# A change to a kernel

A Trainium2 kernel in raw Bass. Each change is traced through the code before it is run; then its result is given, and at the end why.

## The inputs

From the reference program:

~~~python
kernel_name = 'mk_gnn_preln_d4_gnn_r32_31c411'
~~~

The reference program's inputs, by name, type and shape:

~~~text
x: float32 [256, 512]
src: int32 [8192]
dst: int32 [8192]
edge_attr_20: float32 [8192, 20]
edge_attr_3: float32 [8192, 3]
edge_attr_64: float32 [8192, 64]
edge_type_8: int32 [8192]
edge_weight: float32 [8192]
L0_gnn_W: float32 [512, 512]
L0_gnn_b: float32 [512]
L1_gnn_W: float32 [512, 512]
L1_gnn_a_src: float32 [8, 64]
L1_gnn_a_dst: float32 [8, 64]
L1_gnn_et_emb: float32 [8, 8]
L1_gnn_ln_gamma: float32 [512]
L1_gnn_ln_beta: float32 [512]
L2_gnn_W_in2f_s: float32 [128, 128]
L2_gnn_W_in2f_v: float32 [128, 128]
L2_gnn_Wf1: float32 [20, 128]
L2_gnn_bf1: float32 [128]
L2_gnn_Wf2: float32 [128, 768]
L2_gnn_bf2: float32 [768]
L2_gnn_W1_s: float32 [256, 128]
L2_gnn_W1_v: float32 [256, 128]
L2_gnn_W2_s: float32 [128, 128]
L2_gnn_W2_v: float32 [128, 128]
L3_gnn_W1: float32 [1088, 512]
L3_gnn_b1: float32 [512]
L3_gnn_W2: float32 [512, 512]
L3_gnn_b2: float32 [512]
L3_gnn_W3: float32 [1024, 512]
L3_gnn_b3: float32 [512]
L3_gnn_W4: float32 [512, 512]
L3_gnn_b4: float32 [512]
L3_gnn_gamma: float32 [512]
L3_gnn_beta: float32 [512]
~~~

## The kernel

This version passes the check below. Parts that the changes do not touch are left out, as marked.

~~~python
from contextlib import ExitStack
import numpy as np
import concourse.bass as bass
from concourse import mybir
F32 = mybir.dt.float32
F32R = mybir.dt.float32r
BF16 = mybir.dt.bfloat16
I32 = mybir.dt.int32
U8 = mybir.dt.uint8
ALU = mybir.AluOpType
ACT = mybir.ActivationFunctionType
AX = mybir.AxisListType.X
P = 128
N = 256
NH = N // P
E = 8192
C = 512
KC = C // P
T = E // P
G = 4
GE = G * P
NG = T // G
HD = 8
F = 128
RBF = 20
LN_EPS = 1e-5
LOG2 = float(np.log(2.0))
Y0 = float(1.0 / np.sqrt(4.0 * np.pi))
# ... lines 29 to 34 left out
NQ = 16
# ... lines 36 to 42 left out
def gnn_stack(nc, d, out, layers=4):
    with ExitStack() as ctx:
        sems = {}
        def sem(name):
            if name not in sems:
                sems[name] = ctx.enter_context(nc.semaphore(name))
            return sems[name]
        def sb(name, shape, dt=F32):
            return ctx.enter_context(nc.sbuf_tensor(name, shape, dt))
# ... lines 52 to 54 left out
        PS = ctx.enter_context(nc.psum_tensor("PS", [P, 8 * BANK], F32))
        def bank(k, n=1):
            return PS[:, k * BANK:(k + n) * BANK]
        node_row = sb("node_row", [P, N])
        node_col = sb("node_col", [P, NH])
        ident = sb("ident", [P, P])
# ... lines 61 to 68 left out
        X = sb("X", [P, NH, C])
        Hn = sb("Hn", [P, NH, C])
        WN = sb("WN", [P, KC, C])
        LW_32 = under("LW_32", 8 * C, F32)
        HID = sb("HID", [P, 4, 2, GE], F32R)
        LW = LW_32[:].rearrange("p (k c) -> p k c", k=8)
        V = sb("V", [P, 4, C])
        U = sb("U", [P, 3584])
# ... lines 77 to 82 stand in the diff
        rs = sb("rs", [P, 4, NH])
        ST_16 = under("ST_16", 2 * NH * GE)
        ST = sb("ST", [P, 2, NH, GE], F32R)
        DT_16 = under("DT_16", 2 * NH * GE)
        DT = sb("DT", [P, 2, NH, GE], F32R)
# ... lines 88 to 90 left out
        TAB = sb("TAB", [P, 2, 2, NH, C], F32R)
# ... lines 92 to 101 left out
        WEA = sb("WEA", [P, 2, C], F32R)
# ... lines 103 to 105 left out
        EB = sb("EB", [P, 2, GE], F32R)
# ... lines 107 to 110 left out
        part = sb("part", [P, 2 * NH * HD])
# ... lines 112 to 123 left out
        W1sv = sb("W1sv", [P, 2, 2, F])
        W2sv = sb("W2sv", [P, 2, F])
# ... lines 126 to 156 left out
        hT = u(2048, KC, N)
        l1_t = u(2056, NH, C)
# ... lines 159 to 176 left out
        UA = [u(0, 2, C), u(1024, 2, C)]
        l3_buf = {"a": [u(m * GE, GE) for m in range(G)], "b": [u(2048 + k * C, C) for k in range(2)]}
        l2_agg = u(0, NH, 8, F)
        aggT = WN[:].rearrange("p a b -> p (a b)").rearrange("p (a b) -> p a b", a=8)
        SV = u(2048, 4, N)
        s2 = u(3072, 2, N)
        agg3 = u(0, NH, C)
        h3T = WF2_32[:].rearrange("p (a b) -> p a b", a=KC)
# ... lines 185 to 206 left out
        def soft_step(t):
# ... lines 208 to 220 stand in the diff
            if isinstance(g, int) and not 0 <= n < T:
# ... lines 222 to 249 left out
        def _(sp):
# ... lines 251 to 286 left out
                sp.wait_ge(sem("f_ev"), t + 1)
# ... lines 288 to 311 left out
            if layers > 2:
                def filter_load(t):
                    if t >= 4:
                        sp.wait_ge(sem("l2_msg"), t - 3)
# ... lines 316 to 327 left out
                for t in range(T):
                    if t >= 4:
                        filter_load(t)
                    if t == T // 2 and layers > 3:
                        sp.wait_ge(sem("f_w_ps"), (KP + 4) * G)
                        load(sp, LW, d["L3_W1ab"], "L3_W1ab")
                    late = loop_tile(t - 5)
# ... lines 335 to 346 stand in the diff
                for r in (64, 96):
# ... lines 348 to 358 left out
                sp.wait_ge(sem("l3_w2split"), 1)
# ... lines 360 to 368 stand in the diff
                      allow_small_or_imprecise_dtypes=True).then_inc(sem("iotas"), 1)
            pool.iota(node_col[:], [[P, NH]], base=0, channel_multiplier=1,
                      allow_small_or_imprecise_dtypes=True).then_inc(sem("iotas"), 1)
            pool.iota(part[:, 2:3].bitcast(I32), [[0, 1]], base=0, channel_multiplier=1).then_inc(sem("iotas"), 1)
# ... lines 373 to 377 left out
            def onehot_T(dst, row_, b, g):
                for h in range(NH):
# ... lines 380 to 385 stand in the diff
                        pool.wait_ge(sem("l1_hs_ps"), g * G - G)
                    onehot_T(ST, src_row, b, g).then_inc(sem("l1_st"), 1)
# ... lines 388 to 399 left out
                        pool.wait_ge(sem("l2_scat"), g * G - G)
# ... lines 401 to 409 left out
            if layers > 3:
                pool.wait_ge(sem("l1_mg_ps"), 1)
                pool.memset(f(EB[:]), 1.0).then_inc(sem("l3_eb"), 1)
        @block.scalar
        def _(act):
            chain = Chain(act, "act_chain")
            act.preload_act_table_set("natural_log_exp_and_others")
            def rsqrt_guess(tag, v, y):
                act.wait_ge(sem("rsqrt_v"), RSQRT.index(tag) + 1)
# ... lines 419 to 425 stand in the diff
                    act.activation(dst[:, 2 * q:2 * q + 2, :].rearrange("p a b -> p (a b)"), bank(k0 + q),
                                   ACT.Copy).then_inc(sem("turned"), 1)
            act.wait_ge(sem("in_idx_runs"), 16)
            act.activation(idx_bytes[:], idx_runs, ACT.Copy).then_inc(sem("idx_bytes"), 1)
            def sources(t0, t1):
                fl = lambda a: a.rearrange("p a b -> p (a b)")
                for t in range(t0, t1, G):
                    for j in range(t, t + G):
                        last = act.activation(fl(SN16[1][:, j:j + 1]), node_row16[:], ACT.Square,
                                              bias=src_neg[:, T // 2 + j:T // 2 + j + 1])
                    chain(last)
                    act.activation(fl(SN16[1][:, t:t + G]), fl(SN16[1][:, t:t + G]), ACT.Relu, bias=1.0,
                                   scale=-1.0).then_inc(sem("l0_sources"), 1)
# ... lines 439 to 476 left out
                act.activation(stage, filter_bank(t), ACT.Copy, scale=ew[:, t:t + 1]).then_inc(sem("f_ev"), 1)
# ... lines 478 to 483 left out
                act.wait_ge(sem("in_l2_weights"), 80)
# ... lines 485 to 534 left out
            if layers > 2:
# ... lines 536 to 540 left out
                    act.wait_ge(sem("turned_ps"), 2 * TURNS.index("n2") + k + 1)
                    act.activation(hT[:, :, k * P:(k + 1) * P], bank(3 + k).rearrange("p (a b) -> p a b", a=4),
                                   ACT.Copy).then_inc(sem("turned"), 1)
# ... lines 544 to 548 left out
                    act.wait_ge(sem("l2_msg"), t + 1)
                    act.wait_ge(sem("l2_outer"), t + 1)
                    if free:
                        act.wait_ge(sem("l2_scat"), t - 1)
                    act.activation(MSG[:, q, 0], l2_m[:, q, 0:8].rearrange("p a b -> p (a b)"),
                                   ACT.Copy).then_inc(sem("l2_hi"), 1)
                def outer(t, q, free):
# ... lines 556 to 558 left out
                    for k in range(3):
                        last = act.activation(l2_m[:, q, 2 + k], l2_m[:, q, 8], ACT.Copy,
                                              scale=Yv[:, bass.ds(t, 1), k])
# ... lines 562 to 573 left out
                for i in range(1, NG // 2 - 1):
                    group(i, 0, False, False)
# ... lines 576 to 587 stand in the diff
                act.preload_act_table_set("mish")
                transposed("n3", 3, h3T)
# ... lines 590 to 596 stand in the diff
                        act.wait_ge(sem("l3a_ps"), n + 1)
# ... lines 598 to 600 left out
                    else:
                        act.wait_ge(sem("l3b_x"), n + 1)
                        hi, x = MSG[:, j // 2, 0, j % 2 * C:(j % 2 + 1) * C], y
                        if n >= G:
                            act.wait_ge(sem("l3_scat"), n + 1 - G)
# ... lines 606 to 609 left out
                def body(g, p, steps=G, a=True):
                    for kind, n, j in l3_units(g, steps, a):
                        activated(kind, n, j, p)
                body(0, 0)
                body(1, 1)
                for i in range(1, NG // 2):
# ... lines 616 to 637 stand in the diff
                        m = pe.matmul(bank(k0 + h), xT[:, k, h * P:(h + 1) * P], w[:, w0 + k, :],
                                      start=start and k == 0, stop=stop and k == nk - 1)
                return m
# ... lines 641 to 662 left out
                    pe.wait_ge(sem("turned"), 2 * TURNS.index("n0") + 2)
# ... lines 664 to 708 left out
                    pe.wait_ge(sem("f_ev"), t)
                elif t >= 2:
                    pe.wait_ge(sem("f_ev"), t - 1)
# ... lines 712 to 721 left out
            if layers > 1:
# ... lines 723 to 725 left out
                    pe.wait_ge(sem("turned"), 2 * TURNS.index("n1") + q + 1)
# ... lines 727 to 731 left out
                pe.wait_ge(sem("in_l2_weights"), 80)
# ... lines 733 to 793 left out
                pe.wait_ge(sem("f_ev"), KP * G)
# ... lines 795 to 803 left out
                m.then_inc(sem("l1_den"), 1)
# ... lines 805 to 834 left out
# ... lines 835 to 842 stand in the diff
                    m.then_inc(sem("turned_ps"), 1)
                pe.wait_ge(sem("in_l2_weights"), 80)
                pe.wait_ge(sem("f_ev"), KT * G)
                for h in range(NH):
                    pe.wait_ge(sem("turned"), 2 * TURNS.index("n2") + h + 1)
# ... lines 848 to 851 left out
                def gather(t):
# ... lines 853 to 855 left out
                    if t >= 3:
                        pe.wait_ge(sem("l2_msg"), t - 2)
# ... lines 858 to 861 left out
                def scatter(t, g, b, j, start, stop):
# ... lines 863 to 865 left out
                    for h in range(NH):
                        for c in range(2):
# ... lines 868 to 873 stand in the diff
# ... lines 874 to 887 left out
                for i in range(1, NG // 2 - 1):
                    group(i, 0, False, False)
# ... lines 890 to 941 stand in the diff
# ... lines 942 to 951 left out
                def scatter(n, b, j):
                    pe.wait_ge(sem("l3b_lo"), n + 1)
                    first, last = isinstance(n, int) and n == 0, isinstance(n, int) and n == T - 1
                    for h in range(NH):
                        s = slice(j % 2 * C, (j % 2 + 1) * C)
# ... lines 957 to 973 stand in the diff
                        tile = l3_tile(g, m - 2)
                        if tile is not None:
                            if tile[1] == 0:
# ... lines 977 to 1014 stand in the diff
            tt, ts, stt, cp = dve.tensor_tensor, dve.tensor_scalar, dve.scalar_tensor_tensor, dve.tensor_copy
            def split(hi, lo, src):
                chain(cp(hi, src))
# ... lines 1018 to 1052 stand in the diff
                return last
# ... lines 1054 to 1060 left out
            chain(ts(part[:, 5:6].bitcast(I32), part[:, 2:3].bitcast(I32), 3, None, ALU.logical_shift_right))
            chain(cp(part[:, 0:2], part[:, 4:6].bitcast(I32)))
            chain(ts(part[:, 8:8 + NQ], node_row[:, 0:NQ], part[:, 1:2], None, ALU.is_equal))
# ... lines 1064 to 1069 stand in the diff
            chain(cp(dst_col[:], idx_raw[:, 1]))
# ... lines 1071 to 1085 left out
                dve.tensor_reduce(r_v, r_sq, AX, ALU.add).then_inc(sem("rsqrt_v"), 1)
# ... lines 1087 to 1089 left out
                dve.wait_ge(sem("rsqrt_y"), RSQRT.index("r2") + 1)
# ... lines 1091 to 1110 left out
            cp(rs[:, 0], bank(2)[:, 0:2 * NH:2]).then_inc(sem("rsqrt_v"), 1)
            dve.wait_ge(sem("rsqrt_y"), RSQRT.index("deg") + 1)
# ... lines 1113 to 1123 left out
            if layers > 1:
# ... lines 1125 to 1132 left out
                chain(stt(type_factor, bank(7).rearrange("p (t h) -> p t h", t=T), 1.0,
                          ew[:].unsqueeze(2).to_broadcast([P, T, HD]), ALU.add, ALU.mult))
# ... lines 1135 to 1142 stand in the diff
                dve.wait_ge(sem("f_split_hi"), 1)
                tt(WF2[:, 1], raw_f[:, 0], f(WF2[:, 0]), ALU.subtract).then_inc(sem("f_split"), 1)
                tt(BF2[32:33], raw_f[32:33, 1], f(BF2[32:33]), ALU.subtract).then_inc(sem("f_split"), 1)
                def filter_low(g):
                    hi, lo = filter_hid(g)
                    dve.wait_ge(sem("f_hi"), g + 1)
                    tt(lo, soft[g % 2], f(hi), ALU.subtract).then_inc(sem("f_lo"), 1)
# ... lines 1150 to 1269 left out
                tt(L[:], L[:], active, ALU.subtract).then_inc(sem("l1_shift"), 1)
                dve.wait_ge(sem("l1_p"), 1)
                split3(lambda k: P24[:, :, k], L[:], active).then_inc(sem("l1_p24"), 1)
                def message(t, b, j, wait):
# ... lines 1274 to 1278 left out
                    tt(l1_m[:, q].rearrange("p (a b) -> p a b", a=HD), bank(4 + q).rearrange("p (a b) -> p a b", a=HD),
                       p, ALU.mult).then_inc(sem("l1_msg"), 1)
# ... lines 1281 to 1286 stand in the diff
                    for j in range(G):
                        t = g * G + j
                        message(t, b, j, not (begin and j < 2))
                        if not (begin and j == 0):
# ... lines 1291 to 1296 stand in the diff
                    group(i, 0, False, False)
                    group(i, 1, False, False)
                group(NG // 2 - 1, 0, False, False)
# ... lines 1300 to 1321 stand in the diff
                    dve.wait_ge(sem("l2_tab"), h + 1)
                    last = stt(TAB[:, 0, 1, h], bank(5 + h), float(1.0 / np.sqrt(F)), f(TAB[:, 0, 0, h]),
# ... lines 1324 to 1341 left out
                    tt(m[:, 1], m[:, 1], w[:, 1], ALU.mult).then_inc(sem("l2_msg"), 1)
# ... lines 1343 to 1358 left out
                    group(i, 1, False, False)
# ... lines 1360 to 1391 stand in the diff
                raw = u(0, 3, C)
                chain(cp(WEA[:, 0], raw[:, 0]))
# ... lines 1394 to 1397 left out
                def features(g, b):
                    dve.wait_ge(sem("in_ea"), g * 32 + 32)
                    cp(EA[:, b], ea_raw).then_inc(sem("l3_ea_hi"), 1)
# ... lines 1401 to 1405 left out
                        dve.wait_ge(sem("l3a_ps"), g * G - G)
                    features(g, b)
                    onehot_T(ST, src_row, b, g)
                def onehots_D(g, b):
                    onehot_T(DT, dst_row, b, g).then_inc(sem("l3_onehots"), 1)
                def onehots_E(g, b, wait):
                    if wait:
                        dve.wait_ge(sem("l3_scat"), g * G - G)
# ... lines 1414 to 1417 left out
                onehots_D(0, 0)
# ... lines 1419 to 1426 stand in the diff
                    else:
                        c = slice(j % 2 * C, (j % 2 + 1) * C)
# ... lines 1429 to 1431 left out
                    tt(lo, l3_scratch(kind, n, j), f(hi), ALU.subtract).then_inc(sem(f"l3{kind}_lo"), 1)
                def biased(n, j):
                    dve.wait_ge(sem("l3b_ps"), n + 1)
                    tt(l3_scratch("b", n, j), l3_bank("b", n, j), B2[:], ALU.add).then_inc(sem("l3b_x"), 1)
                def body(g, p, nxt=True):
                    early = isinstance(g, int) and g < 2
                    for kind, n, j in l3_units(g, G, True):
                        if kind == "b":
                            biased(n, j)
                            continue
                        if n > LAG:
                            low("b", n - 1 - LAG, (j - 1 - LAG) % G, p)
                        low(kind, n, j, p)
                        if nxt and kind == "a" and j == 0:
                            onehots(g + 1, 1 - p, not (isinstance(g, int) and g == 0))
                        if nxt and kind == "a" and j == 1:
                            onehots_D(g + 1, 1 - p)
                        if kind == "a" and j == G - 1:
                            onehots_E(g, p, not early)
# ... lines 1451 to 1458 left out
                for kind, n, j in l3_units(NG, LAG, False):
# ... lines 1460 to 1487 stand in the diff
    "idx_rows": lambda a: np.stack([a["src"], a["dst"]]),
    "types": lambda a: np.repeat(a["edge_type_8"].reshape(T // NQ, NQ, P).transpose(1, 0, 2).reshape(NQ, E // NQ), HD, axis=0),
# ... lines 1490 to 1498 left out
    "emb": lambda a: np.tile(a["L1_gnn_et_emb"], (NQ, 1)),
# ... lines 1500 to 1534 left out
~~~

## The check

Each version is built for the chip and then run in the instruction-level simulator with its race detector on. The run must end, and the outputs must be finite and agree with the reference within bounds. A version can fail by a data race, a semaphore race, a deadlock, NaN or inf, wrong values, a read of memory that it has not written, or a refusal by the build. The simulator fills memory that was never written with NaN and refuses most reads of bytes that still belong to an earlier tile.

## Change 1, to the kernel above

~~~diff
--- before.py
+++ after.py
@@ -77,6 +77,7 @@
         stats = sb("stats", [P, NH, 6])
         mv = sb("mv", [P, NH, 2])
         mlog2 = sb("mlog2", [P, 1])
+        eps = sb("eps", [P, 1])
         a_col = sb("a_col", [P, 2, KC])
         l2_table = nc.dram_tensor("l2_filter_w", (T, P, C), F32, kind="Internal").ap()
         nt = sb("nt", [P, 2, NH, HD])
@@ -208,13 +209,15 @@
             return (KP + (t - 6) // 8, (t - 6) % 8) if t >= 6 and (t - 6) % 8 < 3 else None
         def low_group(t):
             return KP + t // 8 - 1 if t % 8 == 1 and t > 8 else None
+        turned_bank = (4, 7, 0, 1)
+        V_bank = (3, 4, 7)
         def l2_bank(t):
             return bank((4, 5, 7)[t % 3])
         def hidden_bank(g):
             return bank(7)
-        RSQRT = ("n0", "r2", "deg", "n1", "n1o", "n2", "n3", "n3o")
+        RSQRT = ("n0", "r2", "deg", "n1", "n1o", "n2", "n3", "n3o0", "n3o1")
         NORMS = ("n0", "n1", "n2", "n3")
-        TURNS = ("n0", "n1", "n2", "n3", "n3a", "n3u")
+        TURNS = ("n0", "n1", "n2", "n3")
         LAG = 5
         def l3_tile(g, m):
             n = g * G + m - LAG
@@ -335,12 +338,12 @@
                     if late is not None:
                         filter_store(late)
             if layers > 3:
-                sp.wait_ge(sem("l1_out"), 1)
+                sp.wait_ge(sem("x_done"), 2)
                 load(sp, V[:, 0], row(d["L3_b3"]), "l3_vectors")
                 load(sp, V[:, 1], row(d["L3_b4"]), "l3_vectors")
                 load(sp, V[:, 2], row(d["L3_gamma"]), "l3_vectors")
                 load(sp, V[:, 3], row(d["L3_beta"]), "l3_vectors")
-                sp.wait_ge(sem("l2_out"), 1)
+                sp.wait_ge(sem("l2_ps"), NH)
                 load(sp, WN[:], d["L3_W2"], "L3_W2")
                 for r in range(2):
                     load(sp, u(0, 3, C)[64 * r:64 * r + 64, 0], d["W1c"], "l3_edge_weights")
@@ -360,9 +363,10 @@
                 load(sp, WN[:], d["L3_W4"], "L3_W4")
                 sp.wait_ge(sem("l3_tab_ps"), 2)
                 load(sp, LW, d["L3_W3"], "L3_W3")
-            sp.wait_ge(sem("x_done"), layers)
-            sp.dma_start(out, X[:]).then_inc(sem("out"), 16)
-            sp.wait_ge(sem("out"), 16)
+            for h in range(NH):
+                sp.wait_ge(sem("x_done"), 4 + h)
+                sp.dma_start(out[:, h], X[:, h]).then_inc(sem("out"), 16)
+            sp.wait_ge(sem("out"), 16 * NH)
         @block.gpsimd
         def _(pool):
             pool.iota(node_row[:], [[1, N]], base=0, channel_multiplier=0,
@@ -380,6 +384,11 @@
                     last = pool.tensor_scalar(dst[:, b, h], row_[:, g * GE:(g + 1) * GE], node_col[:, h:h + 1], None,
                                               ALU.is_equal)
                 return last
+            c = 1.0 / float(np.sqrt(2 * F))
+            pool.wait_ge(sem("in_l2_weights"), 80)
+            for w, scale in ((W1sv[:, 0, 0], c * Y0), (W1sv[:, 0, 1], c / float(np.sqrt(3.0))), (W1sv[:, 1, 0], c),
+                             (W1sv[:, 1, 1], c * Y0), (W2sv[:], 1.0 / float(np.sqrt(F)))):
+                pool.tensor_scalar(w, w, scale, None, ALU.mult).then_inc(sem("l2_scaled"), 1)
             if layers > 1:
                 def sources(g, b, wait):
                     if wait:
@@ -419,7 +428,13 @@
                 chain(act.activation(y, v, ACT.Ln))
                 act.activation(y, y, ACT.Exp, scale=-0.5).then_inc(sem("rsqrt_y"), 1)
             def norm(tag):
-                rsqrt_guess(tag, rs[:, 0], rs[:, 1])
+                act.wait_ge(sem("rsqrt_v"), RSQRT.index(tag) + 1)
+                chain(act.activation(rs[:, 1], mv[:, :, 1], ACT.Ln, bias=eps[:, 0:1]))
+                act.activation(rs[:, 1], rs[:, 1], ACT.Exp, scale=-0.5).then_inc(sem("rsqrt_y"), 1)
+            def norm_half(tag, h):
+                act.wait_ge(sem("rsqrt_v"), RSQRT.index(tag) + 1)
+                chain(act.activation(rs[:, 1, h:h + 1], mv[:, h, 1:2], ACT.Ln, bias=eps[:, 0:1]))
+                act.activation(rs[:, 1, h:h + 1], rs[:, 1, h:h + 1], ACT.Exp, scale=-0.5).then_inc(sem("rsqrt_y"), 1)
             def transposed(tag, k0, dst):
                 for q in range(2):
                     act.wait_ge(sem("turned_ps"), 2 * TURNS.index(tag) + q + 1)
@@ -576,12 +591,16 @@
                     group(i, 1, False, False)
                 group(NG // 2 - 1, 0, False, False)
                 group(NG // 2 - 1, 1, False, True)
-                act.wait_ge(sem("l2_aggT_ps"), 1)
+                act.wait_ge(sem("l2_scat"), T)
+                for k in range(2):
+                    act.activation(l2_agg[:, 1, 4 * k:4 * k + 4].rearrange("p a b -> p (a b)"), bank(2 + k),
+                                   ACT.Copy).then_inc(sem("l2_agg_act"), 1)
                 for k in (0, 3):
-                    act.activation(aggT[:, 2 * k:2 * k + 2].rearrange("p a b -> p (a b)"), bank(4 + k),
+                    act.wait_ge(sem("l2_aggT_ps"), k + 1)
+                    act.activation(aggT[:, 2 * k:2 * k + 2].rearrange("p a b -> p (a b)"), bank(turned_bank[k]),
                                    ACT.Copy).then_inc(sem("l2_aggT_act"), 1)
                 act.wait_ge(sem("l2_S_ps"), 1)
-                act.activation(s2[:, 0], bank(4)[:, 0:N], ACT.Softplus).then_inc(sem("l2_S_ln"), 1)
+                act.activation(s2[:, 0], bank(2)[:, 0:N], ACT.Softplus).then_inc(sem("l2_S_ln"), 1)
                 act.preload_act_table_set("natural_log_exp_and_others")
             if layers > 3:
                 norm("n3")
@@ -590,7 +609,7 @@
                 for w in range(2):
                     act.wait_ge(sem("l3_tab_ps"), w + 1)
                     for h in range(NH):
-                        act.activation(TAB[:, w, 0, h], bank((5, 1)[w] + h), ACT.Copy).then_inc(sem("l3_tab_hi"), 1)
+                        act.activation(TAB[:, w, 0, h], bank((1, 5)[w] + h), ACT.Copy).then_inc(sem("l3_tab_hi"), 1)
                 def activated(kind, n, j, p):
                     y = l3_scratch(kind, n, j)
                     if kind == "a":
@@ -616,22 +635,27 @@
                     body(i * 2, 0)
                     body(i * 2 + 1, 1)
                 body(NG, 0, steps=LAG, a=False)
-                transposed("n3a", 0, hT)
+                act.wait_ge(sem("l3_scat"), T)
+                act.activation(agg3[:, 1], bank(7), ACT.Copy).then_inc(sem("l3_agg_act"), 1)
+                act.wait_ge(sem("l3_turned_ps"), 2)
+                act.activation(hT[:, :, P:N], bank(1).rearrange("p (a b) -> p a b", a=KC),
+                               ACT.Copy).then_inc(sem("l3_hT_act"), 1)
                 for h in range(NH):
                     act.wait_ge(sem("l3_u_x"), h + 1)
                     act.activation(UA[0][:, h], UA[0][:, h], ACT.Mish).then_inc(sem("l3_u"), 1)
                 act.preload_act_table_set("natural_log_exp_and_others")
-                norm("n3o")
+                for h in range(NH):
+                    norm_half(f"n3o{h}", h)
         @block.tensor
         def _(pe):
             def transpose_nodes(tag, src, k0):
-                pe.wait_ge(sem("h_ready"), NORMS.index(tag) + 1)
-                for k in range(KC):
-                    for h in range(NH):
+                for h in range(NH):
+                    pe.wait_ge(sem("h_ready"), NORMS.index(tag) * NH + h + 1)
+                    for k in range(KC):
                         o = bank(k0 + k // 2)[:, (k % 2) * N + h * P:(k % 2) * N + h * P + P]
                         m = pe.transpose(o, src[:, h, k * P:(k + 1) * P], ident[:])
-                    if k % 2:
-                        m.then_inc(sem("turned_ps"), 1)
+                        if h and k % 2:
+                            m.then_inc(sem("turned_ps"), 1)
             def node_mm(k0, xT, w, nk=KC, w0=0, start=True, stop=True):
                 for h in range(NH):
                     for k in range(nk):
@@ -835,8 +859,8 @@
                 for t in range(KP * G, KT * G):
                     filter_tile(t)
             if layers > 2:
-                pe.wait_ge(sem("h_ready"), NORMS.index("n2") + 1)
-                for h in range(NH):
+                for h in range(NH):
+                    pe.wait_ge(sem("h_ready"), NORMS.index("n2") * NH + h + 1)
                     for k in range(4):
                         src = Hn[:, h, 0:F] if k == 0 else Hn[:, h, F + k - 1:C:3]
                         m = pe.transpose(bank(3 + h)[:, k * P:(k + 1) * P], src, ident[:])
@@ -868,6 +892,8 @@
                             m = both(bank(2 * h + c), EN[:, b, j, h * P:(h + 1) * P],
                                      MSG[:, j % 2, 0, c * C:(c + 1) * C], MSG[:, j % 2, 1, c * C:(c + 1) * C],
                                      start, stop)
+                        if stop and h == 0:
+                            m.then_inc(sem("l2_scat_h0"), 1)
                     m.then_inc(sem("l2_scat"), 1)
                 def group(i, b, first, last):
                     g = i * 2 + b
@@ -890,52 +916,66 @@
                     group(i, 1, False, False)
                 group(NG // 2 - 1, 0, False, False)
                 group(NG // 2 - 1, 1, False, True)
+                pe.wait_ge(sem("l2_msg"), T - 1)
+                pe.wait_ge(sem("f_ev"), T)
+                for h in range(NH):
+                    for k in range(4):
+                        src = X[:, h, 0:F] if k == 0 else X[:, h, F + k - 1:C:3]
+                        pe.matmul(bank(5 + h)[:, k * F:(k + 1) * F], ident[:], src, start=k == 0, stop=False,
+                                  skip_group_check=True)
                 scatter(T - 1, NG - 1, 1, G - 1, False, True)
                 for h in range(NH):
-                    pe.wait_ge(sem("l2_agg"), h + 1)
                     for k in range(8):
-                        m = pe.transpose(bank(4 + k // 2)[:, (k % 2) * N + h * P:(k % 2) * N + h * P + P],
+                        if k % 4 == 0:
+                            pe.wait_ge(sem("l2_agg_act" if h else "l2_agg"), k // 4 + 1)
+                        m = pe.transpose(bank(turned_bank[k // 2])[:, (k % 2) * N + h * P:(k % 2) * N + h * P + P],
                                          l2_agg[:, h, k], ident[:])
-                m.then_inc(sem("l2_aggT_ps"), 1)
+                        if h and k % 2:
+                            m.then_inc(sem("l2_aggT_ps"), 1)
+                pe.wait_ge(sem("l2_scaled"), 5)
                 pe.wait_ge(sem("l2_aggT_act"), 1)
-                pe.wait_ge(sem("in_l2_weights"), 80)
                 for k in range(2):
-                    m = pe.matmul(bank(4)[:, 0:N], W1sv[:, 0, k], aggT[:, k], start=k == 0, stop=k == 1)
+                    m = pe.matmul(bank(2)[:, 0:N], W1sv[:, 0, k], aggT[:, k], start=k == 0, stop=k == 1)
                 m.then_inc(sem("l2_S_ps"), 1)
+                pe.wait_ge(sem("l2_aggT"), 2)
                 pe.wait_ge(sem("l2_aggT_act"), 2)
-                pe.wait_ge(sem("l2_aggT"), 1)
                 for c in range(3):
                     for k in range(2):
-                        m = pe.matmul(bank(5 + c)[:, 0:N], W1sv[:, 1, k], aggT[:, 2 + 3 * k + c],
+                        m = pe.matmul(bank(V_bank[c])[:, 0:N], W1sv[:, 1, k], aggT[:, 2 + 3 * k + c],
                                       start=k == 0, stop=k == 1)
-                m.then_inc(sem("l2_V_ps"), 1)
-                pe.wait_ge(sem("l2_SV"), 1)
-                pe.wait_ge(sem("in_l2_weights"), 80)
-                for h in range(NH):
-                    for k in range(4):
-                        m = pe.matmul(bank(h)[:, k * F:(k + 1) * F], SV[:, k, h * P:(h + 1) * P],
-                                      W2sv[:, min(k, 1)], start=True, stop=True)
-                m.then_inc(sem("l2_ps"), 1)
+                    m.then_inc(sem("l2_V_ps"), 1)
+                for k in range(4):
+                    pe.wait_ge(sem("l2_SV"), k + 1)
+                    for h in range(NH):
+                        m = pe.matmul(bank(5 + h)[:, k * F:(k + 1) * F], SV[:, k, h * P:(h + 1) * P],
+                                      W2sv[:, min(k, 1)], start=False, stop=True, skip_group_check=True)
+                        if k == 3:
+                            m.then_inc(sem("l2_ps"), 1)
             if layers > 3:
                 transpose_nodes("n3", Hn, 3)
                 pe.wait_ge(sem("turned"), 2 * TURNS.index("n3") + 2)
                 pe.wait_ge(sem("in_L3_W1ab"), 16)
-                node_mm(5, h3T, LW).then_inc(sem("l3_tab_ps"), 1)
-                node_mm(1, h3T, LW, w0=KC).then_inc(sem("l3_tab_ps"), 1)
-                def edge_in(g, b, m):
+                node_mm(1, h3T, LW).then_inc(sem("l3_tab_ps"), 1)
+                pe.wait_ge(sem("x_done"), 3)
+                node_mm(5, h3T, LW, w0=KC).then_inc(sem("l3_tab_ps"), 1)
+                def edge_src(g, b, m):
                     n = g * G + m
                     if m == 0:
                         pe.wait_ge(sem("l3_onehots"), g + 1)
                     if not (isinstance(n, int) and n < G):
                         pe.wait_ge(sem("l3a_y"), n + 1 - G)
                     s = slice(m * P, (m + 1) * P)
-                    for w, oh in enumerate((ST, DT)):
-                        for h in range(NH):
-                            for part in range(2):
-                                pe.matmul(bank(m), TAB[:, w, part, h, s], oh[:, b, h], start=w + h + part == 0,
-                                          stop=False)
+                    for h in range(NH):
+                        for part in range(2):
+                            pe.matmul(bank(m), TAB[:, 0, part, h, s], ST[:, b, h], start=h + part == 0, stop=False)
                     pe.matmul(bank(m), WEA[:, 0, s], EA[:, b], start=False, stop=False)
-                    pe.matmul(bank(m), WEA[:, 1, s], EB[:, b], start=False, stop=True).then_inc(sem("l3a_ps"), 1)
+                    pe.matmul(bank(m), WEA[:, 1, s], EB[:, b], start=False, stop=False)
+                def edge_dst(g, b, m):
+                    s = slice(m * P, (m + 1) * P)
+                    for h in range(NH):
+                        for part in range(2):
+                            i = pe.matmul(bank(m), TAB[:, 1, part, h, s], DT[:, b, h], start=False, stop=h + part == 2)
+                    i.then_inc(sem("l3a_ps"), 1)
                 def edge_hid(n, b, j):
                     if j == 0:
                         pe.wait_ge(sem("l3a_lo"), n + G)
@@ -957,17 +997,18 @@
                         m = both(bank(6 + h), EN[:, b, j, h * P:(h + 1) * P], MSG[:, j // 2, 0, s],
                                  MSG[:, j // 2, 1, s], first, last)
                     m.then_inc(sem("l3_scat"), 1)
+                def node_in(h, k0, k1):
+                    for k in range(k0, k1):
+                        pe.matmul(bank(4 + h), h3T[:, k, h * P:(h + 1) * P], LW[:, k, :], start=k == 0, stop=False)
                 def body(g, b, steps=G, a=True):
                     for m in range(steps):
                         if m == LAG:
                             pe.wait_ge(sem("in_L3_W3"), 16)
                             pe.wait_ge(sem("l3b_x"), T - G)
-                            for h in range(NH):
-                                for k in range(KC):
-                                    pe.matmul(bank(4 + h), h3T[:, k, h * P:(h + 1) * P], LW[:, k, :],
-                                              start=k == 0, stop=False)
+                            node_in(0, 0, KC)
                         if a:
-                            edge_in(g, b, m)
+                            edge_src(g, b, m)
+                            edge_dst(g, b, m)
                         tile = l3_tile(g, m)
                         if tile is not None:
                             edge_hid(tile[0], b if m < LAG - G else 1 - b, tile[1])
@@ -977,38 +1018,56 @@
                                 pe.wait_ge(sem("l3_en"), g)
                             scatter(tile[0], b if m - 2 < LAG - G else 1 - b, tile[1])
                 pe.wait_ge(sem("l3_ready"), 1)
-                body(0, 0)
+                edge_src(0, 0, 0)
+                edge_src(0, 0, 1)
+                pe.wait_ge(sem("l3_ready"), 2)
+                edge_dst(0, 0, 0)
+                edge_dst(0, 0, 1)
+                for m in range(2, G):
+                    edge_src(0, 0, m)
+                    edge_dst(0, 0, m)
                 body(1, 1)
                 for i in range(1, NG // 2):
                     body(i * 2, 0)
                     body(i * 2 + 1, 1)
                 body(NG, 0, steps=LAG + 2, a=False)
-                def transpose_any(tag, src, k0):
+                def turn(h, src):
                     for k in range(KC):
-                        for h in range(NH):
-                            o = bank(k0 + k // 2)[:, (k % 2) * N + h * P:(k % 2) * N + h * P + P]
-                            m = pe.transpose(o, src[:, h, k * P:(k + 1) * P], ident[:])
-                        if k % 2:
-                            m.then_inc(sem("turned_ps"), 1)
-                pe.wait_ge(sem("l3_agg"), 1)
-                transpose_any("n3a", agg3, 0)
-                pe.wait_ge(sem("turned"), 2 * TURNS.index("n3a") + 2)
-                for h in range(NH):
-                    for k in range(KC):
+                        m = pe.transpose(bank(h)[:, k * P:(k + 1) * P], src[:, h, k * P:(k + 1) * P], ident[:])
+                    m.then_inc(sem("l3_turned_ps"), 1)
+                def node_agg(h, k0, k1):
+                    for k in range(k0, k1):
                         m = pe.matmul(bank(4 + h), hT[:, k, h * P:(h + 1) * P], LW[:, KC + k, :],
                                       start=False, stop=k == KC - 1)
-                    m.then_inc(sem("l3_u_ps"), 1)
-                pe.wait_ge(sem("in_L3_W4"), 16)
-                for h in range(NH):
-                    pe.wait_ge(sem("l3_u"), h + 1)
-                    for k in range(KC):
-                        m = pe.transpose(bank(h)[:, k * P:(k + 1) * P], UA[0][:, h, k * P:(k + 1) * P], ident[:])
-                    m.then_inc(sem("turned_ps"), 1)
-                    pe.wait_ge(sem("turned"), 2 * TURNS.index("n3u") + h + 1)
-                    for k in range(KC):
+                    if k1 == KC:
+                        m.then_inc(sem("l3_u_ps"), 1)
+                def node_out(h, k0, k1):
+                    for k in range(k0, k1):
                         m = pe.matmul(bank(2 + h), hT[:, k, h * P:(h + 1) * P], WN[:, k, :],
                                       start=k == 0, stop=k == KC - 1)
-                    m.then_inc(sem("l3_out_ps"), 1)
+                    if k1 == KC:
+                        m.then_inc(sem("l3_out_ps"), 1)
+                node_in(1, 0, 2)
+                pe.wait_ge(sem("l3_agg"), 1)
+                turn(0, agg3)
+                pe.wait_ge(sem("l3_agg_act"), 1)
+                turn(1, agg3)
+                node_in(1, 2, KC)
+                pe.wait_ge(sem("l3_hT"), 1)
+                node_agg(0, 0, KC)
+                pe.wait_ge(sem("l3_hT_act"), 1)
+                node_agg(1, 0, 2)
+                pe.wait_ge(sem("l3_u"), 1)
+                turn(0, UA[0])
+                node_agg(1, 2, KC)
+                pe.wait_ge(sem("in_L3_W4"), 16)
+                pe.wait_ge(sem("l3_hT"), 2)
+                node_out(0, 0, 2)
+                pe.wait_ge(sem("l3_u"), 2)
+                turn(1, UA[0])
+                node_out(0, 2, KC)
+                pe.wait_ge(sem("l3_hT"), 3)
+                node_out(1, 0, KC)
         @block.vector
         def _(dve):
             chain = Chain(dve, "dve_chain")
@@ -1018,35 +1077,36 @@
                 return tt(lo, src, f(hi), ALU.subtract)
             def newton(y, v, t):
                 chain(tt(t, y, y, ALU.mult))
-                chain(tt(t, t, v, ALU.mult))
-                chain(ts(t, t, -0.5, 1.5, ALU.mult, ALU.add))
-                chain(tt(y, y, t, ALU.mult))
-            def moments(tag, src, counted=False):
-                if not counted:
-                    for h in range(NH):
-                        last = dve.bn_stats(stats[:, h], src[:, h])
-                    chain(last)
+                chain(stt(t, t, -0.5, v, ALU.mult, ALU.mult))
+                chain(stt(y, t, 1.5, y, ALU.add, ALU.mult))
+            def moments(tag, src):
+                for h in range(NH):
+                    last = dve.bn_stats(stats[:, h], src(h))
+                chain(last)
                 for h in range(NH):
                     last = dve.bn_aggr(mv[:, h], stats[:, h])
-                chain(last)
-                ts(rs[:, 0], mv[:, :, 1], LN_EPS, None, ALU.add).then_inc(sem("rsqrt_v"), 1)
+                last.then_inc(sem("rsqrt_v"), 1)
+                dve.wait_ge(sem("rsqrt_v"), RSQRT.index(tag) + 1)
+                ts(rs[:, 0], mv[:, :, 1], LN_EPS, None, ALU.add)
+            def rsqrt(tag, centred):
+                chain(centred)
                 dve.wait_ge(sem("rsqrt_y"), RSQRT.index(tag) + 1)
                 newton(rs[:, 1], rs[:, 0], rs[:, 2])
             def relu_norm(tag):
-                moments(tag, X)
-                for h in range(NH):
-                    last = ts(Hn[:, h], X[:, h], mv[:, h, 0:1], rs[:, 1, h:h + 1], ALU.subtract, ALU.mult)
-                chain(last)
-                ts(Hn[:], Hn[:], 0.0, None, ALU.max).then_inc(sem("h_ready"), 1)
-            def affine_norm(tag, src, gamma, beta, counted=False):
-                moments(tag, src, counted)
+                moments(tag, lambda h: X[:, h])
+                for h in range(NH):
+                    last = ts(Hn[:, h], X[:, h], mv[:, h, 0:1], 0.0, ALU.subtract, ALU.max)
+                rsqrt(tag, last)
+                for h in range(NH):
+                    ts(Hn[:, h], Hn[:, h], rs[:, 1, h:h + 1], None, ALU.mult).then_inc(sem("h_ready"), 1)
+            def affine_norm(tag, src, gamma):
+                moments(tag, lambda h: src[:, h])
                 for h in range(NH):
                     last = stt(src[:, h], src[:, h], mv[:, h, 0:1], gamma, ALU.subtract, ALU.mult)
-                chain(last)
-                for h in range(NH):
-                    last = stt(src[:, h], src[:, h], rs[:, 1, h:h + 1], beta, ALU.mult, ALU.add)
-                chain(last)
-                return tt(X[:], X[:], src, ALU.add)
+                rsqrt(tag, last)
+                for h in range(NH):
+                    last = stt(X[:, h], src[:, h], rs[:, 1, h:h + 1], X[:, h], ALU.mult, ALU.add)
+                return last
             def onehot_T(dst, row_, b, g):
                 for h in range(NH):
                     last = ts(dst[:, b, h], row_[:, bass.ds(g * GE, GE)], node_col[:, h:h + 1], None, ALU.is_equal)
@@ -1064,6 +1124,7 @@
             chain(ts(upper[:], upper[:], float(NQ), 1.0, ALU.mult, ALU.add))
             chain(ts(ident[:], node_row[:, 0:P], node_col[:, 0:1], None, ALU.is_equal))
             chain(dve.memset(mlog2[:], -LOG2))
+            chain(dve.memset(eps[:], LN_EPS))
             dve.wait_ge(sem("in_idx"), 16)
             chain(cp(src_col[:], idx_raw[:, 0]))
             ts(src_neg, src_col[:], -1.0, None, ALU.mult).then_inc(sem("src_neg"), 1)
@@ -1135,8 +1196,7 @@
             dve.wait_ge(sem("l0_ps"), 1)
             for h in range(NH):
                 last = stt(X[:, h], bank(h), dis[:, h:h + 1], X[:, h], ALU.mult, ALU.add)
-            chain(last)
-            ts(rs[:, 3], rs[:, 0], 0.0, None, ALU.mult).then_inc(sem("x_done"), 1)
+            last.then_inc(sem("x_done"), 1)
             dve.wait_ge(sem("x_done"), 1)
             if layers > 1:
                 relu_norm("n1")
@@ -1281,6 +1341,15 @@
                 def low(t, q):
                     dve.wait_ge(sem("l1_hi"), t + 1)
                     tt(MSG[:, q, 1, 0:C], l1_m[:, q], f(MSG[:, q, 0, 0:C]), ALU.subtract).then_inc(sem("l1_lo"), 1)
+                def denominators():
+                    dve.wait_ge(sem("l1_den"), 1)
+                    den = bank(2, NH).rearrange("p (n w) -> p n w", n=NH)[:, :, 0:3 * HD].rearrange(
+                        "p n (w h) -> p n h w", w=3)
+                    chain(dve.tensor_reduce(nt[:, 0], den, AX, ALU.add))
+                    chain(ts(nt[:, 0], nt[:, 0], 1e-10, None, ALU.add))
+                    chain(dve.reciprocal(nt[:, 0], nt[:, 0]))
+                def with_beta(beta):
+                    return tt(X[:], X[:], beta.unsqueeze(1).to_broadcast([P, NH, C]), ALU.add)
                 def group(i, b, first, last):
                     g = i * 2 + b
                     begin = first and b == 0
@@ -1291,6 +1360,11 @@
                             low(t - 1, (j - 1) % 2)
                         if low_group(t) is not None:
                             filter_low(low_group(t))
+                        if t == 13:
+                            denominators()
+                        if t == 15:
+                            dve.wait_ge(sem("in_l1_affine"), 32)
+                            chain(with_beta(V[:, 2]))
                 group(0, 0, True, False)
                 group(0, 1, False, False)
                 for i in range(1, NG // 2 - 1):
@@ -1300,22 +1374,14 @@
                 group(NG // 2 - 1, 1, False, True)
                 low(T - 1, 1)
                 filter_low(NG - 1)
-                dve.wait_ge(sem("l1_den"), 1)
-                den = bank(2, NH).rearrange("p (n w) -> p n w", n=NH)[:, :, 0:3 * HD].rearrange(
-                    "p n (w h) -> p n h w", w=3)
-                chain(dve.tensor_reduce(nt[:, 0], den, AX, ALU.add))
-                chain(ts(nt[:, 0], nt[:, 0], 1e-10, None, ALU.add))
-                chain(dve.reciprocal(nt[:, 0], nt[:, 0]))
                 dve.wait_ge(sem("l1_scat"), T)
                 for h in range(NH):
                     last = tt(l1_t[:, h].rearrange("p (a b) -> p a b", a=HD), bank(h).rearrange("p (a b) -> p a b", a=HD),
                               nt[:, 0, h].unsqueeze(2).to_broadcast([P, HD, C // HD]), ALU.mult)
                 chain(last)
                 chain(tt(l1_t, l1_t, Hn[:], ALU.add))
-                dve.wait_ge(sem("in_l1_affine"), 32)
-                affine_norm("n1o", l1_t, V[:, 1], V[:, 2]).then_inc(sem("x_done"), 1)
+                affine_norm("n1o", l1_t, V[:, 1]).then_inc(sem("x_done"), 1)
                 dve.wait_ge(sem("x_done"), 2)
-                ts(rs[:, 3], rs[:, 0], 0.0, None, ALU.mult).then_inc(sem("l1_out"), 1)
             if layers > 2:
                 relu_norm("n2")
                 for h in range(NH):
@@ -1360,32 +1426,36 @@
                 group(NG // 2 - 1, 0, False, False)
                 group(NG // 2 - 1, 1, False, True)
                 low(T - 1, 1)
-                dve.wait_ge(sem("l2_scat"), T)
-                c = 1.0 / float(np.sqrt(2 * F))
-                for h in range(NH):
-                    a = bank(2 * h, 2).rearrange("p (a b) -> p a b", a=8)
-                    for k0, k1, scale in ((0, 1, c * Y0), (1, 2, c / float(np.sqrt(3.0))), (2, 5, c), (5, 8, c * Y0)):
-                        last = ts(l2_agg[:, h, k0:k1], a[:, k0:k1], scale, None, ALU.mult)
-                    last.then_inc(sem("l2_agg"), 1)
-                dve.wait_ge(sem("l2_aggT_ps"), 1)
-                cp(aggT[:, 2:6].rearrange("p a b -> p (a b)"), bank(5, 2)).then_inc(sem("l2_aggT"), 1)
-                dve.wait_ge(sem("l2_V_ps"), 1)
-                for k in range(3):
-                    cp(SV[:, 1 + k], bank(5 + k)[:, 0:N])
+                dve.wait_ge(sem("l2_scat_h0"), 1)
+                for k in range(2):
+                    cp(l2_agg[:, 0, 4 * k:4 * k + 4].rearrange("p a b -> p (a b)"), bank(k)).then_inc(sem("l2_agg"), 1)
+                for k in range(1, 3):
+                    dve.wait_ge(sem("l2_aggT_ps"), k + 1)
+                    cp(aggT[:, 2 * k:2 * k + 2].rearrange("p a b -> p (a b)"),
+                       bank(turned_bank[k])).then_inc(sem("l2_aggT"), 1)
                 dve.wait_ge(sem("l2_S_ln"), 1)
                 ts(SV[:, 0], s2[:, 0], -LOG2, None, ALU.add).then_inc(sem("l2_SV"), 1)
-                dve.wait_ge(sem("l2_ps"), 1)
-                c = 1.0 / float(np.sqrt(F))
-                for h in range(NH):
-                    a = bank(h).rearrange("p (a b) -> p a b", a=4)
-                    stt(X[:, h, 0:F], a[:, 0], c, X[:, h, 0:F], ALU.mult, ALU.add)
-                    xv = X[:, h, F:C].rearrange("p (f i) -> p i f", i=3)
-                    last = stt(xv, a[:, 1:4], c, xv, ALU.mult, ALU.add)
+                for k in range(3):
+                    dve.wait_ge(sem("l2_V_ps"), k + 1)
+                    cp(SV[:, 1 + k], bank(V_bank[k])[:, 0:N]).then_inc(sem("l2_SV"), 1)
+                dve.wait_ge(sem("l2_ps"), NH)
+            if layers > 3:
+                def by_kind(a, k):
+                    return a[:, 0:F] if k == 0 else a[:, F:C].rearrange("p (f i) -> p i f", i=3)
+                moments("n3", lambda h: bank(5 + h))
+                for h in range(NH):
+                    for k in range(2):
+                        new = bank(5 + h).rearrange("p (a b) -> p a b", a=4)
+                        last = ts(by_kind(Hn[:, h], k), new[:, 1:4] if k else new[:, 0], mv[:, h, 0:1], 0.0,
+                                  ALU.subtract, ALU.max)
+                rsqrt("n3", last)
+                for h in range(NH):
+                    ts(Hn[:, h], Hn[:, h], rs[:, 1, h:h + 1], None, ALU.mult).then_inc(sem("h_ready"), 1)
+                for h in range(NH):
+                    new = bank(5 + h).rearrange("p (a b) -> p a b", a=4)
+                    cp(by_kind(X[:, h], 0), new[:, 0])
+                    last = cp(by_kind(X[:, h], 1), new[:, 1:4])
                 last.then_inc(sem("x_done"), 1)
-                dve.wait_ge(sem("x_done"), 3)
-                ts(rs[:, 3], rs[:, 0], 0.0, None, ALU.mult).then_inc(sem("l2_out"), 1)
-            if layers > 3:
-                relu_norm("n3")
                 dve.wait_ge(sem("in_L3_W2"), 16)
                 split(W2S[:, 0], W2S[:, 1], WN[:]).then_inc(sem("l3_w2split"), 1)
                 dve.wait_ge(sem("in_l3_edge_weights"), 64)
@@ -1419,8 +1489,8 @@
                 for w in range(2):
                     for h in range(NH):
                         dve.wait_ge(sem("l3_tab_hi"), w * NH + h + 1)
-                        last = tt(TAB[:, w, 1, h], bank((5, 1)[w] + h), f(TAB[:, w, 0, h]), ALU.subtract)
-                last.then_inc(sem("l3_ready"), 1)
+                        last = tt(TAB[:, w, 1, h], bank((1, 5)[w] + h), f(TAB[:, w, 0, h]), ALU.subtract)
+                    last.then_inc(sem("l3_ready"), 1)
                 def low(kind, n, j, p):
                     if kind == "a":
                         hi, lo = HT[:, p, 0, j], HT[:, p, 1, j]
@@ -1460,28 +1530,38 @@
                     biased(n, j)
                     low(kind, n, j, 0)
                 dve.wait_ge(sem("l3_scat"), T)
-                for h in range(NH):
-                    last = cp(agg3[:, h], bank(6 + h))
-                last.then_inc(sem("l3_agg"), 1)
-                dve.wait_ge(sem("in_l3_vectors"), 64)
-                for h in range(NH):
-                    tt(Hn[:, h], Hn[:, h], V[:, 1], ALU.add)
+                cp(agg3[:, 0], bank(6)).then_inc(sem("l3_agg"), 1)
+                def turned(h, n):
+                    dve.wait_ge(sem("l3_turned_ps"), n)
+                    cp(hT[:, :, h * P:(h + 1) * P],
+                       bank(h).rearrange("p (a b) -> p a b", a=KC)).then_inc(sem("l3_hT"), 1)
                 def bias(h):
                     dve.wait_ge(sem("l3_u_ps"), h + 1)
                     tt(UA[0][:, h], bank(4 + h), V[:, 0], ALU.add).then_inc(sem("l3_u_x"), 1)
-                def turned_u(h):
-                    dve.wait_ge(sem("turned_ps"), 2 * TURNS.index("n3u") + h + 1)
-                    cp(hT[:, :, h * P:(h + 1) * P], bank(h).rearrange("p (a b) -> p a b", a=KC)).then_inc(sem("turned"), 1)
-                bias(0)
-                bias(1)
-                turned_u(0)
-                turned_u(1)
-                for h in range(NH):
+                def normed(h):
+                    v, y, w = rs[:, 0, h:h + 1], rs[:, 1, h:h + 1], rs[:, 2, h:h + 1]
+                    r = RSQRT.index(f"n3o{h}") + 1
                     dve.wait_ge(sem("l3_out_ps"), h + 1)
                     chain(tt(UA[1][:, h], bank(2 + h), Hn[:, h], ALU.add))
-                    last = dve.bn_stats(stats[:, h], UA[1][:, h])
-                chain(last)
-                affine_norm("n3o", UA[1], V[:, 2], V[:, 3], counted=True).then_inc(sem("x_done"), 1)
+                    chain(dve.bn_stats(stats[:, h], UA[1][:, h]))
+                    dve.bn_aggr(mv[:, h], stats[:, h]).then_inc(sem("rsqrt_v"), 1)
+                    dve.wait_ge(sem("rsqrt_v"), r)
+                    ts(v, mv[:, h, 1:2], LN_EPS, None, ALU.add)
+                    chain(stt(UA[1][:, h], UA[1][:, h], mv[:, h, 0:1], V[:, 2], ALU.subtract, ALU.mult))
+                    dve.wait_ge(sem("rsqrt_y"), r)
+                    newton(y, v, w)
+                    stt(X[:, h], UA[1][:, h], y, X[:, h], ALU.mult, ALU.add).then_inc(sem("x_done"), 1)
+                dve.wait_ge(sem("in_l3_vectors"), 64)
+                turned(0, 1)
+                for h in range(NH):
+                    tt(Hn[:, h], Hn[:, h], V[:, 1], ALU.add)
+                with_beta(V[:, 3])
+                bias(0)
+                turned(0, 3)
+                bias(1)
+                turned(1, 4)
+                normed(0)
+                normed(1)
 _INS = {
     "x": lambda a: a["x"].reshape(NH, P, C).transpose(1, 0, 2),
     "idx_cols": lambda a: np.stack([a["src"].reshape(T, P).T, a["dst"].reshape(T, P).T], 1),
~~~

### Trace

1. Hunks in order.
 - SBUF `eps` [P,1]. `turned_bank` (4,7,0,1), `V_bank` (3,4,7). `RSQRT` splits n3o. `TURNS` drops n3a and n3u.
 - SP: gates become `x_done` 2 and `l2_ps` NH; output stored by halves.
 - Pool: scales `W1sv`, `W2sv`, `l2_scaled`.
 - ACT: norms read `mv` with bias `eps`; copies for `l2_agg[:,1]`, `aggT`, `agg3[:,1]`, `hT`.
 - PE: `h_ready` per half; `X` seeded into banks 5 and 6; table banks swapped to (1,5); `edge_in` split; new tail.
 - DVE: shorter Newton, relu before scaling, beta added to `X` early, denominators at t=13, n3 from PSUM, new tail.

2. Norm counts. `relu_norm` increments `h_ready` twice, and so does the separate n3 block, so n0..n3 end at 2, 4, 6, 8. `transpose_nodes` waits `NORMS.index(tag) * NH + h + 1`: 1,2 for n0 and 7,8 for n3. n2 waits 5,6. `turned_ps` rises at h=1, k=1 and k=3, when bank k0 and then k0+1 are full. `rsqrt_v` has one increment per `RSQRT` entry; n3o0 is 8 and n3o1 is 9. Closed.

3. Does ACT read `mv` or `eps` too early? `last.then_inc(sem("rsqrt_v"), 1)` sits on the second `bn_aggr`, behind the first in a strict FIFO queue. `eps` is chained in setup, beside `ident`, which n0's transposes need. The omitted call site of n0 is not visible, but its transposes use that `ident`. DVE reads `mv` after its own `rsqrt_v` wait. `rs[:,0]` is written before `centred`, and `chain(centred)` precedes Newton. The Trainium skill's Vector engine page warns that a same-engine read-after-write needs a semaphore; the chain supplies it.

4. Algebra. Newton is t = -0.5·y²·v, then y(t+1.5), as before. relu(x-mu)·r equals relu((x-mu)·r) since r is positive. Beta moved into `X` gives the same sum.

5. Layer 1 loop. t=13 is g=3, j=1; t=15 is g=3, j=3, each met once. Can `l1_den` arrive by t=13? PE's increment stands after the `f_ev` KP·G wait and ahead of the omitted span that must hold the l1 groups; its exact neighbours are left out. Banks 2 and 3 kept the sums until the loop's end before. `X` is read by n1 earlier on DVE; `V[:, 2]` is guarded by `in_l1_affine`. `x_done` 2 follows the last `V` read, so the SP loads of `V` are safe.

6. Pool scaling. The waits on `in_l2_weights` 80 already stand on ACT and on PE before layer 1's gathers, so Pool's wait ahead of its sources adds no visible cycle. Factors: c·Y0 for aggT[0], c/√3 for aggT[1], c for 2..4, c·Y0 for 5..7; these match the removed scaling. SBUF operands only. PE waits `l2_scaled` 5.

7. Seeding. `pe.wait_ge(sem("l2_msg"), T - 1)` is 63, so messages 0..62 have been read. t=63 uses bank 4, t=62 bank 7, t=61 bank 5; bank 5 is free. Bank 6 could only hold a filter tile or an early table, and `f_ev` T covers the filter evictions. Does that wait deadlock? Message 62 needs gathers already issued, and scatter 62 precedes. Only k=0 has `start`, which clears the bank's bits; k=1..3 overwrite clear columns and set them. The Trainium skill's PSUM page states this. The later `start=False` matmuls then add onto the seed, and no start hits banks 5 or 6 in between. Column order k·F matches `X[:, h, F + k - 1:C:3]`.

8. Layer 2 tail banks. `l2_scat_h0` fires only with `stop`, on h=0 c=1, so banks 0 and 1 are final. DVE copies 0,1 and ACT copies 2,3. PE h=0 k=0 writes bank 4, whose message 63 preceded scatter 63. k=4 writes bank 0 after `l2_agg` 2. h=1 waits `l2_agg_act` 1 then 2. `l2_aggT_ps` reaches 1..4 for banks 4,7,0,1; ACT waits 1 and 4, DVE 2 and 3.
 S goes to bank 2, read by ACT under `l2_agg_act`. V goes to 3 (`l2_agg_act` 2), 4 (`l2_aggT_act` 1), 7 (`l2_aggT` 1). `l2_SV` counts 1..4 in the order PE waits for. `l2_ps` reaches 2.

9. SP overwrites. After `l2_ps` 2, `WN` (aggT) and u(0,3,C) (l2_agg) have been read by PE, since the matmuls complete in order. Closed by `sp.wait_ge(sem("l2_ps"), NH)`.

10. n3 from PSUM. `bn_stats` reads 512 fp32 of one bank; permuted columns leave mean and variance alone. `by_kind` gives [P,F] or [P,3,F] on both sides. DVE takes one PSUM tensor per instruction. PE transposes to banks 3 and 4, freed by the `l2_SV` copies; tables go to banks 1 and 2, then `x_done` 3 before 5 and 6. `X` overwrite comes after PE's seed reads, through `l2_ps`.

11. Layer 3 start. `l3_ready` 1 covers both low halves of table 0, so banks 1,2 are free and TAB w=0 is complete. `edge_src(0,0,0)` and `(0,0,1)` open groups in banks 0 and 1, separate banks. `l3_ready` 2 precedes `edge_dst`. The final term has h+part=2 with stop. For g=0, n is at most -2, so no hidden tile or scatter is lost from `body(0, 0)`.

12. Layer 3 tail. `l3_turned_ps`: turn(0,agg3)=1, turn(1,agg3)=2, turn(0,UA)=3, turn(1,UA)=4. DVE waits 1,3,4; ACT waits 2. `l3_hT`: 1,2,3 as PE expects.
 `UA[0]` shares bytes with `agg3`: bias(0) waits `l3_u_ps` 1, after both turns. hT half 0 is rewritten after turned 3, behind node_agg(0); half 1 after turned 4, behind node_agg(1, 2, KC). Bank 5 starts at `node_in(1, 0, 2)` after `l3b_x` T-G, the same guard as before; the `l3_bank` map is left out, but the wait also preceded the former bank 5 write.
 Cycle check: bias(1) needs u_ps 2, which needs l3_u 1 and turn 3; bias(0) supplies it. turn(1,UA) needs l3_u 2 from bias(1), which DVE reaches after turned(0,3). No cycle.

13. `Hn` and `X` additions are unchained. They precede bias(0), whose increment leads through ACT and PE to `l3_out_ps`, awaited before `normed` reads them. `x_done` goes 4, 5, and SP waits 4+h. Closed.

14. Weighing. No printed line gives a fault. The riskiest access is the seed of banks 5 and 6 from `X`, closed by the `l2_msg` 63 and `f_ev` T waits and by the single `start`. What remains is in unseen lines: the position of `l1_den` and of the l2 weight load. The forecast is a pass.

Verdict before the run: it passes the check (chance of passing: 82 in 100).

### Result

The version passed the check.

## Why change 1 passed

A near version failed with a data race:

~~~text
PsumBankConflict: PSUM bank conflict (core 0): DVE READ(PS) and the earlier PE WRITE(PS) both use PSUM bank 3, partitions 0-31, and nothing orders them: the earlier instruction is PE instruction #3206 and engine DVE is only synchronized with PE instructions through #3204.
Prior Instruction I-6183 :  PE Matmult out=[dt.float32@PS_set+1792:[[4096, 128], [1, 256]]] in=[dt.float32@WN_set+1536:[[2048, 128], [1, 256]], dt.float32@W1sv_set+384:[[512, 128], [1, 128]]] start_tensor_calc=False stop_tensor_calc=True tile_size=(128, 128) tile_position=(0, 0)  update:S[l2_V_ps]++1
[cut]
~~~

From that version to this one:

~~~diff
--- before.py
+++ after.py
@@ -211,4 +211,5 @@
             return KP + t // 8 - 1 if t % 8 == 1 and t > 8 else None
         turned_bank = (4, 7, 0, 1)
+        V_bank = (3, 4, 7)
         def l2_bank(t):
             return bank((4, 5, 7)[t % 3])
@@ -921,5 +922,5 @@
                     for k in range(4):
                         src = X[:, h, 0:F] if k == 0 else X[:, h, F + k - 1:C:3]
-                        pe.matmul(bank(5 + h)[:, k * F:(k + 1) * F], ident[:], src, start=True, stop=False,
+                        pe.matmul(bank(5 + h)[:, k * F:(k + 1) * F], ident[:], src, start=k == 0, stop=False,
                                   skip_group_check=True)
                 scatter(T - 1, NG - 1, 1, G - 1, False, True)
@@ -941,5 +942,5 @@
                 for c in range(3):
                     for k in range(2):
-                        m = pe.matmul(bank(3 + c // 2)[:, c % 2 * N:c % 2 * N + N], W1sv[:, 1, k], aggT[:, 2 + 3 * k + c],
+                        m = pe.matmul(bank(V_bank[c])[:, 0:N], W1sv[:, 1, k], aggT[:, 2 + 3 * k + c],
                                       start=k == 0, stop=k == 1)
                     m.then_inc(sem("l2_V_ps"), 1)
@@ -1437,5 +1438,5 @@
                 for k in range(3):
                     dve.wait_ge(sem("l2_V_ps"), k + 1)
-                    cp(SV[:, 1 + k], bank(3 + k // 2)[:, k % 2 * N:k % 2 * N + N]).then_inc(sem("l2_SV"), 1)
+                    cp(SV[:, 1 + k], bank(V_bank[k])[:, 0:N]).then_inc(sem("l2_SV"), 1)
                 dve.wait_ge(sem("l2_ps"), NH)
             if layers > 3:
~~~

The place closest to breaking is the hand-over of the three V products while PE is still running. PE increments `l2_V_ps` after each `c`, and DVE starts its copy for `k` at `dve.wait_ge(sem("l2_V_ps"), k + 1)`. PE is then free to write the product for the next `c`. `V_bank = (3, 4, 7)` keeps this right, because each product has its own bank.

The near version used `bank(3 + c // 2)[:, c % 2 * N:c % 2 * N + N]`, which put `c` = 0 and `c` = 1 in the two halves of bank 3. The message names the write at offset 1792 = 3·512 + 256, with `aggT` slot 6 (1536/256) and `W1sv` offset 384. That is `c` = 1, `k` = 1. DVE was synchronized only through #3204, while that matmul is #3206. Two matmuls earlier, #3204 is `c` = 0, `k` = 1, which carries the first increment of `l2_V_ps`. The DVE read is therefore the copy of the first product, released at count 1.

The message's rule is bank and partitions, not bytes. The Trainium skill's PSUM page agrees that disjoint columns of one bank and quadrant still collide.

The repair also changes `start=True` to `start=k == 0` on the seed matmuls. That is a separate fault, in banks 5 and 6, and not the one reported: each later `start` clears the bank's bits, so the `start=False` products would overwrite the seeds of `k` = 0 to 2 instead of adding to them.

The earlier contents are also gone. Bank 3 is covered by `l2_agg_act`, bank 4 by `l2_aggT_act`, and bank 7 by `l2_aggT`. PE has passed all of these waits before the products.

The trace in hindsight. The forecast was right. Step 8 decided it: it assigned V to banks 3, 4 and 7 and named the semaphore that frees each. It checked only the old contents, though. It never asked whether DVE's copy of one product meets PE's write of the next, which is the near version's failure. Step 5 rested on the left-out placement of `l1_den`, step 3 on n0's left-out call site, and step 12 on the left-out `l3_bank` map. The pass settles these for the simulator only; no chip run is shown.

To carry over. When a change replaces one final increment with one per product, so that the reader starts while the writer continues, check that no later product shares a PSUM bank and quadrant with the one being read, even in disjoint columns.
